# Hyperbolic graph network layer with distance filters and pairwise attention

A Trainium2 kernel in raw Bass, and a series of changes to it. Each change is traced through the code, then its result is given.

The kernel works on 64 tiles of 128 node rows in groups of eight tiles. The bodies `prepare`, `between` and `finish` run as two interleaved chains of four turns each, and each chain owns four PSUM banks and its own SBUF buffers. A `step` waits for the chain semaphore to count every earlier step, so the steps of one chain are serial across engines. Side work and DMA transfers wait for the steps before them and for any counts attached to them, and count on their own semaphores ("side", "load", "late", "store"); a later step waits for them only where `beside()`, `stored()` or `through` attaches the full count. `filter_stage` and `attend_stage` are separate per-engine programs with their own semaphores.

## The inputs

The reference program's inputs, by name, type and shape:

~~~text
x: float32 [128, 64, 128]
adj: float32 [128, 64, 64]
L0_gnn_W1: float32 [128, 64]
L0_gnn_b1: float32 [128]
L0_gnn_W2: float32 [128, 128]
L0_gnn_b2: float32 [128]
L0_gnn_Wa: float32 [128, 128]
L0_gnn_Wd1: float32 [128, 128]
L0_gnn_bd1: float32 [128]
L0_gnn_Wd2: float32 [128, 128]
L0_gnn_bd2: float32 [128]
L1_gnn_W: float32 [128, 128]
L1_gnn_b_lin: float32 [128]
L1_gnn_att_w1: float32 [128, 256]
L1_gnn_att_b1: float32 [128]
L1_gnn_att_w2: float32 [1, 128]
L1_gnn_att_b2: float32 [1]
L1_gnn_mlp_w1: float32 [128, 256]
L1_gnn_mlp_b1: float32 [128]
L1_gnn_mlp_w2: float32 [128, 128]
L1_gnn_mlp_b2: float32 [128]
L2_gnn_W: float32 [128, 128]
L2_gnn_b: float32 [128]
L3_gnn_W_msg: float32 [256, 128]
L3_gnn_W_upd: float32 [256, 128]
~~~

## The kernel

This version passes the check below. Parts that the changes do not touch are left out, as marked.

~~~python
from contextlib import ExitStack
import concourse.bass as bass
import numpy as np
from concourse import mybir
F32 = mybir.dt.float32
I32 = mybir.dt.int32
ALU = mybir.AluOpType
ACT = mybir.ActivationFunctionType
AX = mybir.AxisListType.X
P = 128
GRAPHS, NODES = 128, 64
NG = 64
CUTOFF = 5.0
TILES = GRAPHS // 2
PAIRS = NODES * NODES
BANK = 512
BLOCK = 16
BLOCKS = NODES // BLOCK
GT = 8
GROUPS = TILES // GT
GB = GT * P // BANK
CHAINS = 8 // (2 * GB)
LN2 = float(np.log(2.0))
OFFSETS = np.linspace(0.0, CUTOFF, NG, dtype=np.float32)
COEFF = float(np.float32(-0.5) / ((OFFSETS[1] - OFFSETS[0]) * (OFFSETS[1] - OFFSETS[0])))
MIN_NORM = 1e-15
MAX_NORM = 1.0 - 0.004
ONE_LESS = 1.0 - 1e-7
SMALL_SQ = 1.0 / 64
LN_EPS = 1e-5
class Chain:
    def __init__(self, nc, sem, name):
        self.nc, self.sem, self.done = nc, sem(name), 0
        self.signals = {kind: sem(name + "_" + kind) for kind in ("load", "late", "store", "side")}
        self.signalled = {kind: 0 for kind in self.signals}
        self.first = []
        self.steps, self.per_turn = None, None
    def put(self, engine, emit, kind=None, at=0, first=None):
        at += self.done
        for s, count in [(self.sem, at)] * bool(at) + [(self.signals[k], n) for k, n in first]:
            engine.wait_ge(s, count)
        if kind is None:
            emit().then_inc(self.sem, 1)
        else:
            emit(self.signals[kind])
    def step(self, engine, emit):
        first, self.first = self.first, []
        if self.steps is None:
            self.put(engine, emit, first=first)
            self.done += 1
        else:
            self.steps.append((engine, emit, None, self.count, first))
            self.count += 1
    def beside(self, kind, engine, emit, signals):
        if self.steps is None:
            self.put(engine, emit, kind, first=self.first)
        else:
            self.steps.append((engine, emit, kind, self.count, self.first))
        self.signalled[kind] += signals
    def side(self, engine, emit, after=False):
        kept = self.first
        if after:
            self.through("side")
        self.beside("side", engine, lambda s: emit().then_inc(s, 1), 1)
        self.first = kept
    def transfer(self, kind, pairs):
        self.beside(kind, self.nc.sync, lambda s: [self.nc.sync.dma_start(dst, src).then_inc(s, 16)
                                                   for dst, src in pairs], 16 * len(pairs))
    def through(self, kind):
        self.first = self.first + [(kind, self.signalled[kind])]
    def write(self, body, turn, n):
        before = dict(self.signalled)
        self.steps, self.count = [], 0
        body(turn, n)
        steps, self.steps = self.steps, None
        self.per_turn = {kind: self.signalled[kind] - before[kind] for kind in before}
        self.signalled = before
        return steps
def loop_together(turns, chains, body):
    for turn in range(turns):
        lists = [c.write(body, turn, n) for n, c in enumerate(chains)]
        for steps in zip(*lists):
            for c, (engine, emit, kind, at, first) in zip(chains, steps):
                c.put(engine, emit, kind, at, first)
        for c in chains:
            c.done += c.count
            for kind in c.signalled:
                c.signalled[kind] += c.per_turn[kind]
def build(nc, t, out):
    V, A, PE, GP, SP = nc.vector, nc.scalar, nc.tensor, nc.gpsimd, nc.sync
    ctx = ExitStack()
    with ctx:
        def sem(name):
            return ctx.enter_context(nc.semaphore(name))
        def sb(name, shape, dt=F32, where=ctx):
            return where.enter_context(nc.sbuf_tensor(name, shape, dt))
        def dram(name, shape):
            return nc.dram_tensor(name, shape, F32, kind="Internal").ap()
        PS = ctx.enter_context(nc.psum_tensor("PS", [P, 8, BANK], F32))
        def tiles(ap):
            return ap.rearrange("(t p) d -> p t d", p=P)
# ... lines 102 to 115 left out
        def v(emit): cur[0].step(V, emit)
        def a(emit): cur[0].step(A, emit)
        def pe(emit): cur[0].step(PE, emit)
        def gp(emit): cur[0].step(GP, emit)
        def together(body):
            def one(turn, n):
                cur[0], cur[1] = chains[n], n
                body(turn * CHAINS + n, n)
            loop_together(GROUPS // CHAINS, chains, one)
            cur[0], cur[1] = chains[0], 0
            for c in chains:
                c.through("side")
                if c.signalled["store"]:
                    c.through("store")
                c.step(SP, lambda: SP.nop())
        def load(pairs):
            cur[0].transfer("load", pairs)
            cur[0].through("load")
        def store(pairs): cur[0].transfer("store", pairs)
        def stored(): cur[0].through("store")
        def beside(): cur[0].through("side")
        def const(name, shape):
            return sb(name, shape)
        W = {n: const("w_" + n, [P, P]) for n in
# ... lines 140 to 166 left out
        def column(ap):
            return ap.rearrange("(p o) -> p o", o=1)
        def across(ap):
            return ap.rearrange("(o n) -> o n", o=1).broadcast_to([P, ap.shape[0]])
# ... lines 171 to 196 left out
        v(lambda: V.tensor_scalar(cols["off"][:], cols["off"][:], -CUTOFF, 1.0 / (NG - 1), ALU.mult, ALU.mult))
        v(lambda: V.tensor_scalar(cols["att_b2"][:], cols["att_b2"][:], 0.5, None, ALU.mult))
        pe(lambda: PE.transpose(PS[:, 0, 0:P], W["Wmsg_s"][:], ident[:]))
        pe(lambda: PE.transpose(PS[:, 1, 0:P], W["Wmsg_r"][:], ident[:]))
# ... lines 201 to 211 left out
        v(lambda: V.tensor_tensor(rows["bd2"][:], rows["bd2"][:], PS[:, 3, 0:P], ALU.add))
        def ts(o, i, s1, op0, s2=None, op1=None):
            if op1 is None:
                v(lambda: V.tensor_scalar(o, i, s1, None, op0))
            else:
                v(lambda: V.tensor_scalar(o, i, s1, s2, op0, op1))
        def tt(o, x, y, op):
            v(lambda: V.tensor_tensor(o, x, y, op))
        def stt(o, x, s, y, op0, op1):
            v(lambda: V.scalar_tensor_tensor(o, x, s, y, op0, op1))
        def recip(o, i):
            v(lambda: V.reciprocal(o, i))
        def act(o, i, f, scale=1.0, bias=0.0):
            a(lambda: A.activation(o, i, f, bias=bias, scale=scale))
        def rsum(o, i):
            v(lambda: V.tensor_reduce(o, i, AX, ALU.add))
        def series(o, q):
            ts(o, q, 1.0 / 11, ALU.mult)
            for d in (9, 7, 5, 3):
                stt(o, o, 1.0 / d, q, ALU.add, ALU.mult)
            ts(o, o, 1.0, ALU.add)
        def artanh_over(o, q, z, ratio, m, w):
            act(w, ratio, ACT.Ln)
            ts(m, z, 0.1, ALU.max)
            recip(m, m)
            stt(w, w, 0.5, m, ALU.mult, ALU.mult)
            series(o, q)
            tt(w, w, o, ALU.subtract)
            ts(m, q, SMALL_SQ, ALU.is_ge)
            tt(w, w, m, ALU.mult)
            tt(o, o, w, ALU.add)
        def artanh(o, z, q, ratio, m, w):
            ts(m, z, -1.0, ALU.mult, 1.0, ALU.add)
            recip(m, m)
            stt(ratio, z, 1.0, m, ALU.add, ALU.mult)
            tt(q, z, z, ALU.mult)
            artanh_over(o, q, z, ratio, m, w)
            tt(o, o, z, ALU.mult)
        with ExitStack() as c0:
            sq = sb("sq0", [P, P], where=c0)
            tt(sq[:], rows["hb"][:], rows["hb"][:], ALU.mult)
            rsum(tmpc[:, 0:1], sq[:])
            act(tmpc[:, 1:2], tmpc[:, 0:1], ACT.Sqrt)
            ts(tmpc[:, 1:2], tmpc[:, 1:2], MIN_NORM, ALU.max)
# ... lines 256 to 260 left out
            tt(sq[:], rows["hb"][:], rows["hb"][:], ALU.mult)
            rsum(cols["hb2"][:], sq[:])
            tt(sq[:], W["WT"][:], rows["hb"][:], ALU.mult)
            rsum(cols["wh"][:], sq[:])
            for mean, full in ((cols["wd2m"], W["Wd2T"]), (cols["bd2m"], rows["bd2"])):
                rsum(mean[:], full[:])
                ts(mean[:], mean[:], 1.0 / P, ALU.mult)
                ts(full[:], full[:], mean[:], ALU.subtract)
            chains[0].through("late")
            tt(ad[:], ad[:], ad[:], ALU.mult)
            store([(adj_sq, ad[:])])
        def bc(col):
            return col.unsqueeze(2).broadcast_to([P, GT, P])
        def brow(row):
            return row[:].unsqueeze(1).broadcast_to([P, GT, P])
        def flat(buf):
            return buf[:].rearrange("p t d -> p (t d)")
        def S(n):
            return smalls[cur[1]][:, n, :]
        def place(n, width=P):
            first = (2 * cur[1] + n) * GB
            return PS[:, first:first + GB * width // P, :].rearrange("p b (t d) -> p (b t) d", d=width)
        def columns(n):
            return place(n).rearrange("p t d -> p (t d)")
        def centred(X, XC):
            rsum(S(0), X[:])
            ts(S(0), S(0), 1.0 / P, ALU.mult)
            tt(XC[:], X[:], bc(S(0)), ALU.subtract)
        def over_deviation(o, sums):
            ts(o, sums, 1.0 / P, ALU.mult, LN_EPS, ALU.add)
            act(o, o, ACT.Sqrt)
            recip(o, o)
        def each_tile(emit):
            v(lambda: [emit(k) for k in range(GT)][-1])
        def dot_rows(o, x, y, out, least=None):
            s, op = (1.0, ALU.mult) if least is None else (least, ALU.max)
            each_tile(lambda k: V.scalar_tensor_tensor(out[:, k, :], x[:, k, :], s, y[:, k, :], op, ALU.mult,
                                                       accum_out=o[:, k:k + 1]))
        def scaled_sum(out, x, scale, y, sums=None):
            each_tile(lambda k: V.scalar_tensor_tensor(out[:, k, :], x[:, k, :], scale[:, k:k + 1], y[:, k, :],
                                                       ALU.mult, ALU.add,
                                                       accum_out=None if sums is None else sums[:, k:k + 1]))
        def spread(o, X, SQ, minus=None):
            a(lambda: [A.activation(SQ[:, k, :], X[:, k, :], ACT.Square,
                                    bias=0.0 if minus is None else minus[:, k:k + 1],
                                    accum_out=o[:, k:k + 1]) for k in range(GT)][-1])
        def turn_tiles(SRC, n, DST, beside=False, f=ACT.Copy):
            to = place(n)
            def go():
                for k in range(GT):
                    last = PE.transpose(to[:, k, :], SRC[:, k, :], ident[:])
                return last
            if beside:
                copy, sums = flat(DST), columns(n)
                cur[0].side(PE, go, after=True)
                cur[0].side(A, lambda: A.activation(copy, sums, f), after=True)
                return
            pe(go)
            act(flat(DST), columns(n), f)
        def wide(at, parts, beside=False):
            to = columns(at)
            def go():
                for c in range(GB):
                    for n, (w, cols_of) in enumerate(parts):
                        last = PE.matmul(to[:, c * BANK:(c + 1) * BANK], w, cols_of(c),
                                         start=n == 0, stop=n == len(parts) - 1)
                return last
            if beside:
                cur[0].side(PE, go, after=True)
            else:
                pe(go)
        def half(buf):
            return lambda c: flat(buf)[:, c * BANK:(c + 1) * BANK]
        def per_tile(n, lhs, rhs, width=P, more=None):
            region = place(n, width)
            def go():
                for k in range(GT):
                    last = PE.matmul(region[:, k, :], lhs(k), rhs(k), start=True, stop=True)
                    if more is not None:
                        last = PE.matmul(more[0][:, k:k + 1], lhs(k), more[1], start=True, stop=True)
                return last
            pe(go)
            return region
        def side(o, x, y, op):
            cur[0].side(GP, lambda: GP.tensor_tensor(o, x, y, op))
        def buffers(names, tag, where, width=P):
            return [[sb(f"{n}{tag}{c}", [P, GT, width], where=where) for n in names] for c in range(CHAINS)]
        with ExitStack() as c1:
            bufs = buffers(("X", "XC", "SQ", "H", "HT"), "1", c1)
            def prepare(g, n):
                X, XC, SQ, H, HT = bufs[n]
                nodes = bass.ds(g * GT, GT)
                stored()
                load([(X[:], x_in[:, nodes, :])])
                centred(X, XC)
                v(lambda: V.tensor_copy(mean_all[:, nodes], smalls[n][:, 0, :]))
                store([(tiles(xc_d)[:, nodes, :], XC[:])])
                spread(S(1), XC, SQ)
                over_deviation(S(1), S(1))
                beside()
                stt(H[:], XC[:], 0.0, bc(S(1)), ALU.max, ALU.mult)
                turn_tiles(H, 0, HT, beside=True)
                wide(1, [(W["WaT"][:], half(HT))], beside=True)
                rf, sums = rfT[:, bass.ds(g * (GT * P), GT * P)], columns(1)
                cur[0].side(A, lambda: A.activation(rf, sums, ACT.Copy), after=True)
            for c in chains:
                c.side(SP, lambda: SP.nop())
            for c in chains[1:]:
                c.step(SP, lambda: SP.nop())
            together(prepare)
        early.close()
        nc.all_engine_barrier()
        yT = sb("yT", [P, TILES * P])
        with ExitStack() as c2:
            filter_stage(nc, c2, PS, adj_pairs, adj_sq, rfT, yT, W1two, W["W2T"], cols)
        nc.all_engine_barrier()
        U = big[:, 0:TILES * NODES].rearrange("p (t j) -> p t j", j=NODES)
        VT = big[:, TILES * NODES:2 * TILES * NODES].rearrange("p (t j) -> p t j", j=NODES)
        VP = sb("VP", [P, TILES, NODES])
        with ExitStack() as c3:
            bufs = buffers(("X", "XC", "SQ", "H", "HT", "MX"), "3", c3)
            pair_bufs = buffers(("y2", "a1", "den", "n1", "q", "z", "m", "w", "T", "oy", "oy2", "om"), "q", c3, NODES)
            def own_rows(u, b, i):
                return own_d.rearrange("(t b) i u n d -> b i u n t d", b=2)[b, i, u]
            def between(g, n):
                X, XC, SQ, H, HT, MX = bufs[n]
                y2, a1, den, n1, q, z, m, w, T, oy, oy2, om = (x[:] for x in pair_bufs[n])
                nodes = bass.ds(g * GT, GT)
                spare = PS[:, 2 * GB * cur[1], 0:GT]
                stored()
                cur[0].transfer("late", [(X[:], tiles(xc_d)[:, nodes, :])])
                to = columns(0)
                pe(lambda: [PE.matmul(to[:, c * BANK:(c + 1) * BANK], W["Wd1T"][:],
                                      yT[:, bass.ds(g * (GT * P) + c * BANK, BANK)],
                                      start=True, stop=True) for c in range(GB)][-1])
                act(flat(HT), columns(0), ACT.Softplus, bias=cols["bd1"][:])
                cur[0].through("late")
                side(X[:], X[:], brow(rows["bd2"]), ALU.add)
                y3 = per_tile(1, lambda k: HT[:, k, :], lambda k: W["Wd2T"][:], more=(spare, cols["wd2m"][:]))
                beside()
                tt(XC[:], y3, X[:], ALU.add)
                v(lambda: V.scalar_tensor_tensor(mean_all[:, nodes], spare, cols["bd2m"][:], mean_all[:, nodes],
                                                 ALU.add, ALU.add))
                store([(tiles(x1_d)[:, nodes, :], XC[:])])
                turn_tiles(XC, 0, HT, f=ACT.Relu)
                mx = per_tile(1, lambda k: HT[:, k, :], lambda k: W["WT"][:], more=(spare, cols["wh"][:]))
                act(MX[:], mx, ACT.Copy)
                spread(S(3), MX, SQ)
                spread(S(1), XC, SQ)
                over_deviation(S(1), S(1))
                dot_rows(S(2), XC, XC, SQ, least=0.0)
                tt(S(4), spare, S(1), ALU.mult)
                tt(S(0), S(1), S(1), ALU.mult)
                tt(S(2), S(2), S(0), ALU.mult)
                tt(S(3), S(3), S(0), ALU.mult)
                act(S(5), S(2), ACT.Sqrt)
                act(S(6), S(3), ACT.Sqrt)
                ts(S(5), S(5), MIN_NORM, ALU.max)
                ts(S(6), S(6), MIN_NORM, ALU.max)
                ts(S(7), S(5), ONE_LESS, ALU.min)
                artanh(S(8), S(7), S(9), S(10), S(11), S(12))
                recip(S(13), S(5))
                recip(S(14), S(6))
                tt(S(8), S(8), S(13), ALU.mult)
                tt(S(8), S(8), S(6), ALU.mult)
                act(S(8), S(8), ACT.Tanh)
                ts(S(8), S(8), MAX_NORM, ALU.min)
                tt(S(8), S(8), S(14), ALU.mult)
                tt(S(15), S(8), S(8), ALU.mult)
# ... lines 430 to 437 left out
                stt(S(16), S(16), cols["hb2"][:], S(8), ALU.add, ALU.mult)
                tt(S(16), S(16), S(17), ALU.mult)
                tt(S(18), S(16), S(3), ALU.mult)
                tt(S(22), S(15), S(4), ALU.mult)
                stt(S(18), S(22), 2.0, S(18), ALU.mult, ALU.add)
                tt(S(18), S(18), S(16), ALU.mult)
                tt(S(22), S(15), S(15), ALU.mult)
                stt(S(18), S(22), cols["hb2"][:], S(18), ALU.mult, ALU.add)
                ts(S(18), S(18), 0.0, ALU.max)
                act(S(19), S(18), ACT.Sqrt)
                ts(S(19), S(19), MIN_NORM, ALU.max)
                recip(S(19), S(19))
                ts(S(19), S(19), MAX_NORM, ALU.mult, 1.0, ALU.min)
                tt(S(15), S(15), S(19), ALU.mult)
                side(SQ[:], brow(rows["hb"]), bc(S(15)), ALU.mult)
                tt(S(16), S(16), S(19), ALU.mult)
                tt(S(16), S(16), S(1), ALU.mult)
                tt(H[:], MX[:], bc(S(16)), ALU.mult)
                x2, x2_1 = S(20), S(21)
                tt(S(19), S(19), S(19), ALU.mult)
                tt(x2, S(18), S(19), ALU.mult)
                beside()
                tt(H[:], H[:], SQ[:], ALU.add)
                turn_tiles(H, 0, HT, beside=True)
                v(lambda: V.tensor_copy(x2_all[:, nodes], x2))
                ts(x2_1, x2, -1.0, ALU.mult, 1.0, ALU.add)
                ts(S(22), x2, -2.0, ALU.mult, 1.0, ALU.add)
                tt(S(23), S(22), x2, ALU.add)
                tt(S(23), x2_1, S(23), ALU.subtract)
                tt(S(24), x2, x2, ALU.mult)
                tt(S(24), S(24), S(22), ALU.add)
                recip(S(24), S(24))
                tt(S(23), S(23), S(24), ALU.mult)
                tt(S(24), S(23), S(23), ALU.mult)
                tt(S(24), S(24), x2, ALU.mult)
                series(S(25), S(24))
                tt(S(25), S(25), S(23), ALU.mult)
                tt(S(25), S(25), x2_1, ALU.mult)
                cs = S(25)
                v(lambda: V.tensor_copy(cs_all[:, nodes], cs))
                beside()
                act(MX[:], HT[:], ACT.Square)
                first = 2 * GB * cur[1]
                def dots():
                    for k in range(GT):
                        for b in range(2):
                            ri = slice(b * NODES, (b + 1) * NODES)
                            cj = slice(k * NODES, (k + 1) * NODES)
                            PE.matmul(PS[ri, first, cj], HT[:, k, ri], HT[:, k, ri], start=True, stop=True)
                            last = PE.matmul(PS[ri, first + 1, cj], ones[:], MX[:, k, ri], start=True, stop=True)
                    return last
                pe(dots)
                G = PS[:, first, 0:GT * NODES].rearrange("p (t j) -> p t j", j=NODES)
                Y2 = PS[:, first + 1, 0:GT * NODES].rearrange("p (t j) -> p t j", j=NODES)
                def of_i(col):
                    return col.unsqueeze(2).broadcast_to([P, GT, NODES])
                act(y2, Y2, ACT.Copy)
                side(den, y2, of_i(x2), ALU.mult)
                act(a1, G, ACT.Copy, scale=-2.0, bias=1.0)
                side(n1, a1, y2, ALU.add)
                act(oy, Y2, ACT.Copy, scale=-1.0, bias=1.0)
                side(m, oy, of_i(x2_1), ALU.mult)
                r = per_tile(0, lambda k: HT[:, k, :], lambda k: WrlT[:], 2 * P)
                stored()
                act(XC[:], r[:, :, 0:P], ACT.Copy)
                tt(SQ[:], r[:, :, P:2 * P], bc(cs), ALU.mult)
                store([(tiles(h_d)[:, nodes, :], H[:]), (tiles(hw_d)[:, nodes, :], XC[:])]
                      + [(own_rows(u, b, i)[:, nodes, :], buf[b * NODES + i * BLOCK:b * NODES + (i + 1) * BLOCK])
                         for u, buf in enumerate((XC, SQ)) for b in range(2) for i in range(BLOCKS)])
                beside()
                tt(den, den, a1, ALU.add)
                ts(den, den, MIN_NORM, ALU.max)
                side(oy2, oy, oy, ALU.mult)
                recip(den, den)
                tt(q, n1, of_i(x2_1), ALU.subtract)
                side(om, m, den, ALU.mult)
                stt(q, q, 0.0, den, ALU.max, ALU.mult)
                act(z, q, ACT.Sqrt)
                act(w, z, ACT.Ln, bias=1.0)
                beside()
                act(om, om, ACT.Ln)
                ts(z, z, 0.1, ALU.max)
# ... lines 520 to 527 left out
                tt(T, T, den, ALU.mult)
                side(VT[:, nodes, :], oy2, T, ALU.mult)
                tt(m, T, of_i(x2_1), ALU.mult)
                side(VP[:, nodes, :], m, of_i(x2_1), ALU.mult)
                stt(U[:, nodes, :], m, -1.0, n1, ALU.mult, ALU.mult)
            together(between)
# ... lines 534 to 537 left out
        with ExitStack() as c5:
            bufs = buffers(("X", "XC", "SQ", "H", "ST", "UU", "AV", "AB", "ABT"), "5", c5)
            pair_bufs = buffers(("at", "am", "tm", "dg"), "p", c5, NODES)
            for c in range(CHAINS):
# ... lines 542 to 544 left out
            def two_blocks(buf):
                return [(slice(0, NODES), buf[0:NODES, :, 0:NODES]), (slice(NODES, P), buf[NODES:P, :, NODES:P])]
            def finish(g, n):
                X, XC, SQ, H, ST, UU, AV, AB, ABT = bufs[n]
                at, am, tm, dg = pair_bufs[n]
                nodes = bass.ds(g * GT, GT)
                cur[0].transfer("load", [(at[:], tiles(att_d)[:, nodes, :]), (am[:], adj_rows[:, nodes, :]),
                                         (tm[:], adjT_rows[:, nodes, :]), (H[:], tiles(h_d)[:, nodes, :])])
                stored()
                cur[0].transfer("late", [(X[:], tiles(x1_d)[:, nodes, :])]
                                + [(blk, adj_rows[r, nodes, :]) for r, blk in two_blocks(AB)]
                                + [(blk, adjT_rows[r, nodes, :]) for r, blk in two_blocks(ABT)])
                cur[0].through("load")
                side(UU[:], H[:], bc(cs_all[:, nodes]), ALU.mult)
                turn_tiles(UU, 1, SQ, beside=True)
                ts(at[:], at[:], 0.5, ALU.mult, 0.5, ALU.add)
                rsum(S(25), am[:])
                tt(am[:], am[:], at[:], ALU.mult)
                tt(at[:], am[:], U[:, nodes, :], ALU.mult)
                beside()
                rsum(S(0), at[:])
                side(dg[:], same[:].unsqueeze(1).broadcast_to([P, GT, NODES]),
                     S(0).unsqueeze(2).broadcast_to([P, GT, NODES]), ALU.mult)
                tt(am[:], am[:], VP[:, nodes, :], ALU.mult)
                beside()
                for r, blk in two_blocks(AV):
                    tt(blk, am[r, :, :], dg[r, :, :], ALU.add)
                turn_tiles(AV, 0, XC)
                beside()
                sup = per_tile(1, lambda k: H[:, k, :], lambda k: XC[:, k, :])
                act(ST[:], sup, ACT.Copy)
                side(UU[:], UU[:], brow(rows["mlp_b2"]), ALU.add)
                wide(1, [(W["Wm1LT"][:], half(SQ)), (W["Wm1RT"][:], half(ST))])
                act(flat(ST), columns(1), ACT.Silu, bias=cols["mlp_b1"][:])
                z2 = per_tile(0, lambda k: ST[:, k, :], lambda k: W["Wm2T"][:])
                beside()
                tt(UU[:], z2, UU[:], ALU.add)
                side(XC[:], H[:], UU[:], ALU.mult)
                spread(S(1), UU, SQ)
                x2 = x2_all[:, nodes]
                ts(S(4), x2, -1.0, ALU.mult, 1.0, ALU.add)
                act(S(5), S(1), ACT.Sqrt)
                ts(S(5), S(5), MIN_NORM, ALU.max)
                ts(S(6), S(4), MIN_NORM, ALU.max)
                recip(S(6), S(6))
                tt(S(6), S(6), S(5), ALU.mult)
                act(S(6), S(6), ACT.Tanh)
                recip(S(7), S(5))
                tt(S(6), S(6), S(7), ALU.mult)
                tt(S(8), S(6), S(6), ALU.mult)
                tt(S(8), S(8), S(1), ALU.mult)
                beside()
                rsum(S(2), XC[:])
                tt(S(9), S(6), S(2), ALU.mult)
                ts(S(9), S(9), 2.0, ALU.mult, 1.0, ALU.add)
                tt(S(10), S(8), x2, ALU.mult)
                tt(S(10), S(10), S(9), ALU.add)
                ts(S(10), S(10), MIN_NORM, ALU.max)
                recip(S(10), S(10))
                tt(S(4), S(4), S(6), ALU.mult)
                tt(S(4), S(4), S(10), ALU.mult)
                tt(S(9), S(9), S(8), ALU.add)
                tt(S(9), S(9), S(10), ALU.mult)
                tt(S(11), S(9), x2, ALU.mult)
                tt(S(12), S(4), S(2), ALU.mult)
                stt(S(11), S(12), 2.0, S(11), ALU.mult, ALU.add)
                tt(S(11), S(11), S(9), ALU.mult)
                tt(S(12), S(4), S(4), ALU.mult)
                tt(S(12), S(12), S(1), ALU.mult)
                tt(S(11), S(11), S(12), ALU.add)
                ts(S(11), S(11), 0.0, ALU.max)
                act(S(12), S(11), ACT.Sqrt)
                ts(S(13), S(12), MIN_NORM, ALU.max)
                recip(S(14), S(13))
                ts(S(14), S(14), MAX_NORM, ALU.mult, 1.0, ALU.min)
                tt(S(15), S(13), S(14), ALU.mult)
                ts(S(15), S(15), MIN_NORM, ALU.max)
                ts(S(16), S(15), ONE_LESS, ALU.min)
                artanh(S(17), S(16), S(18), S(19), S(20), S(21))
                recip(S(15), S(15))
                tt(S(17), S(17), S(15), ALU.mult)
                tt(S(17), S(17), S(14), ALU.mult)
                tt(S(4), S(4), S(17), ALU.mult)
                side(UU[:], UU[:], bc(S(4)), ALU.mult)
                tt(S(9), S(9), S(17), ALU.mult)
                tt(H[:], H[:], bc(S(9)), ALU.mult)
                beside()
                tt(H[:], H[:], UU[:], ALU.add)
                act(H[:], H[:], ACT.Silu)
                spread(S(22), H, SQ)
                act(S(23), S(22), ACT.Sqrt)
                ts(S(23), S(23), MIN_NORM, ALU.max)
                recip(S(24), S(23))
                act(S(23), S(23), ACT.Tanh)
                ts(S(23), S(23), MAX_NORM, ALU.min)
                tt(S(23), S(23), S(24), ALU.mult)
                cur[0].through("late")
                scaled_sum(X, H, S(23), X, sums=S(0))
                ts(S(0), S(0), -1.0 / P, ALU.mult)
                spread(S(1), X, SQ, S(0))
                over_deviation(S(1), S(1))
                ts(S(25), S(25), 1e-8, ALU.add)
                act(S(25), S(25), ACT.Sqrt)
                recip(S(25), S(25))
                tt(S(1), S(1), S(25), ALU.mult)
                tt(S(0), S(0), S(1), ALU.mult)
                small = smalls[cur[1]]
                a(lambda: [A.activation(H[:, k, :], X[:, k, :], ACT.Relu, scale=small[:, 1, k:k + 1],
                                        bias=small[:, 0, k:k + 1]) for k in range(GT)][-1])
                side(X[:], X[:], brow(rows["L2_b"]), ALU.add)
                sup = per_tile(0, lambda k: H[:, k, :], lambda k: ABT[:, k, :])
                act(ST[:], sup, ACT.Copy)
                y = per_tile(1, lambda k: ST[:, k, :], lambda k: W["Wg"][:])
                beside()
                scaled_sum(X, y, S(25), X, sums=S(0))
                ts(S(0), S(0), -1.0 / P, ALU.mult)
                spread(S(1), X, SQ, S(0))
                over_deviation(S(1), S(1))
                tt(S(0), S(0), S(1), ALU.mult)
                a(lambda: [A.activation(H[:, k, :], X[:, k, :], ACT.Relu, scale=small[:, 1, k:k + 1],
                                        bias=small[:, 0, k:k + 1]) for k in range(GT)][-1])
                side(X[:], X[:], bc(mean_all[:, nodes]), ALU.add)
                turn_tiles(H, 0, UU)
                rsum(S(26), tm[:])
                ts(S(27), S(26), 0.0, ALU.is_gt)
                ts(S(26), S(26), 1.0, ALU.max)
                recip(S(26), S(26))
                tt(S(26), S(26), S(27), ALU.mult)
                y = per_tile(0, lambda k: UU[:, k, :], lambda k: W3[:, 0:2 * P], 2 * P)
                act(XC[:], y[:, :, 0:P], ACT.Copy)
                beside()
                tt(X[:], y[:, :, P:2 * P], X[:], ALU.add)
                y = per_tile(0, lambda k: UU[:, k, :], lambda k: W3[:, 2 * P:3 * P])
                tt(SQ[:], y, bc(S(27)), ALU.mult)
                side(X[:], X[:], SQ[:], ALU.add)
                y = per_tile(1, lambda k: AB[:, k, :], lambda k: XC[:, k, :])
                tt(H[:], y, bc(S(26)), ALU.mult)
                beside()
                tt(X[:], X[:], H[:], ALU.add)
                store([(x_out[:, nodes, :], X[:])])
            together(finish)
        nc.all_engine_barrier()
CHUNK = 1024
QUARTERS = PAIRS // CHUNK
N_CHUNKS = TILES * 2 * QUARTERS
HALF = PAIRS // 2
H_BUFS, GATE_BUFS, PR_BUFS = 6, 3, 2
POSTS_BEHIND = 4
POSTS_AFTER = (1, 2, 3, 2)
SQUARES_AFTER = (0, 1)
GAUSS_AFTER = 2
G_BUFS = 3
def filter_stage(nc, own, PS, adj_pairs, adj_sq, rfT, yT, W1two, W2T, cols):
    V, A, PE, GP, SP = nc.vector, nc.scalar, nc.tensor, nc.gpsimd, nc.sync
    def sem(name):
        return own.enter_context(nc.semaphore(name))
    def sb(name, shape):
        return own.enter_context(nc.sbuf_tensor(name, shape, F32))
    G = [sb(f"f_gauss{n}", [P, PAIRS]) for n in range(G_BUFS)]
    A2 = [[sb(f"f_sq{h}{b}", [P, HALF]) for b in range(2)] for h in range(2)]
    H = [sb(f"f_h{n}", [P, CHUNK]) for n in range(H_BUFS)]
    GATE = [sb(f"f_gate{n}", [P, CHUNK]) for n in range(GATE_BUFS)]
    PR = [sb(f"f_prod{n}", [P, CHUNK]) for n in range(PR_BUFS)]
# ... lines 708 to 711 left out
    def place(c):
        return c // 8, (c % 8) // 2, c % 2
    def pre(b):
        return PS[:, 2 * b:2 * b + 2, :].rearrange("p b n -> p (b n)")
    def post(c):
        return PS[:, 4 + 2 * (c % 2):6 + 2 * (c % 2), :].rearrange("p b n -> p (b n)")
    def sp_program():
        def load_adj(tile):
            if tile >= G_BUFS:
                SP.wait_ge(s_pre, (tile - G_BUFS + 1) * 8)
            for b in range(2):
                SP.dma_start(G[tile % G_BUFS][b * NG:(b + 1) * NG, :],
                             adj_pairs[2 * tile + b:2 * tile + b + 1, :].broadcast_to([NG, PAIRS])
                             ).then_inc(s_adj[tile % G_BUFS], 16)
        def load_squares(tile, h, b):
            if tile >= 1:
                SP.wait_ge(s_gate, (tile - 1) * 8 + 4 * h + 2 + b + 1)
            row = adj_sq[2 * tile + b:2 * tile + b + 1, h * HALF:(h + 1) * HALF]
            SP.dma_start(A2[h][b][:], row.broadcast_to([P, HALF])).then_inc(s_sq[h][b], 16)
# ... lines 731 to 738 left out
    def act_program():
        def half_of(tile, h):
            return G[tile % G_BUFS][:, h * HALF:(h + 1) * HALF]
        def squares(tile, h):
            if h == 0:
                A.wait_ge(s_adj[tile % G_BUFS], (tile // G_BUFS + 1) * 32)
            A.activation(half_of(tile, h), half_of(tile, h), ACT.Square, bias=cols["off"][:]).then_inc(s_diff, 1)
        def gauss(tile):
            for h in range(2):
                A.wait_ge(s_diff, 2 * tile + h + 1)
                A.activation(half_of(tile, h), half_of(tile, h), ACT.Exp, scale=COEFF).then_inc(s_gauss, 1)
# ... lines 750 to 752 left out
        for c in range(N_CHUNKS):
            tile, q, b = place(c)
            A.wait_ge(s_pre, c + 1)
            if c >= H_BUFS:
                A.wait_ge(s_post, c - H_BUFS + 1)
            A.activation(H[c % H_BUFS][:], pre(b), ACT.Softplus, bias=cols["b1"][:]).then_inc(s_ssp, 1)
            if b == 1 and tile + 1 < TILES:
                if q in SQUARES_AFTER:
# ... lines 761 to 776 left out
        def messages(c):
            PE.wait_ge(s_ssp, c + 1)
            if c >= 2:
                PE.wait_ge(s_prod, c - 1)
            for n in range(2):
                last = PE.matmul(PS[:, 4 + 2 * (c % 2) + n, :], W2T[:], H[c % H_BUFS][:, n * BANK:(n + 1) * BANK],
                                 start=True, stop=True)
            last.then_inc(s_post, 1)
# ... lines 785 to 795 left out
    def by_pair(ap):
        return ap.rearrange("p (i j) -> p i j", j=NODES)
    def gp_program():
        for c in range(N_CHUNKS):
            tile, q, b = place(c)
            h = q // 2
            GP.wait_ge(s_sq[h][b], (tile + 1) * 16)
            if c >= GATE_BUFS:
                GP.wait_ge(s_prod, c - GATE_BUFS + 1)
            node = tile * P + b * NODES
            rf = rfT[:, node:node + NODES].unsqueeze(1).broadcast_to([P, CHUNK // NODES, NODES])
            squares = A2[h][b][:, (q % 2) * CHUNK:(q % 2 + 1) * CHUNK]
            GP.tensor_tensor(by_pair(GATE[c % GATE_BUFS][:]), rf, by_pair(squares), ALU.mult).then_inc(s_gate, 1)
    def dve_program():
        def total(c):
            tile, q, b = place(c)
            first = tile * P + b * NODES + q * (CHUNK // NODES)
            V.wait_ge(s_prod, c + 1)
            V.tensor_reduce(yT[:, first:first + CHUNK // NODES], by_pair(PR[c % PR_BUFS][:]), AX,
                            ALU.add).then_inc(s_sum, 1)
# ... lines 816 to 830 left out
DT = 8
DOT_GROUPS = TILES // DT
SETS = TILES * 4
TILE_PAIRS = 2 * PAIRS // 4
SLOTS, SI_BUFS = 3, 4
def attend_stage(nc, own, PS, hw_d, own_d, att_d, U, VT, jmask, imask, w2sel, cols):
    V, A, PE, GP, SP = nc.vector, nc.scalar, nc.tensor, nc.gpsimd, nc.sync
    def sem(name):
        return own.enter_context(nc.semaphore(name))
    def sb(name, shape):
        return own.enter_context(nc.sbuf_tensor(name, shape, F32))
    HW = [sb(f"a_hw{n}", [P, P]) for n in range(2)]
    OWN = [sb(f"a_own{n}", [P, BLOCKS, P]) for n in range(2)]
    USRC = sb("a_u", [P, TILES, BLOCKS, NODES // 2])
    VD = [sb(f"a_vd{n}", [P, TILE_PAIRS]) for n in range(2)]
    UD = [sb(f"a_ud{n}", [P, TILE_PAIRS]) for n in range(2)]
    SI = [sb(f"a_silu{n}", [P, CHUNK]) for n in range(SI_BUFS)]
    ATT = [sb(f"a_att{n}", [P, BANK]) for n in range(2)]
    Z = 7
# ... lines 850 to 853 left out
    def before(engine, s, count):
        if count > 0:
            engine.wait_ge(s, count)
    def rows_of(c):
        return slice(32 * c, 32 * c + 32)
    def sp_program():
        def load_u(g):
            SP.wait_ge(s_ones, g + 1)
            for c in range(4):
                b, j = c // 2, c % 2
                for i in range(BLOCKS):
                    SP.dma_start(USRC[32 * c:32 * c + BLOCK, g * DT:(g + 1) * DT, i, :],
                                 U[b * NODES + i * BLOCK:b * NODES + (i + 1) * BLOCK, g * DT:(g + 1) * DT,
                                   j * 32:j * 32 + 32]).then_inc(s_u[g % 2], 16)
        def load_rows(tile):
            before(SP, s_pair, (tile - 1) * 8)
            n = tile % 2
            SP.dma_start(HW[n][:], hw_d[tile * P:(tile + 1) * P, :]).then_inc(s_rows[n], 16)
            for c in range(4):
                SP.dma_start(OWN[n][rows_of(c), :, :],
                             own_d[2 * tile + c // 2].rearrange("i u n d -> (u n) i d")).then_inc(s_rows[n], 16)
        def store_att(g):
            SP.wait_ge(s_tanh, g + 1)
            for c in range(4):
                b, j = c // 2, c % 2
                for i in range(BLOCKS):
                    rows = 32 * c + DT * i
                    SP.dma_start(att_out[b, i, j, g * DT:(g + 1) * DT],
                                 ATT[g % 2][rows:rows + DT, :].rearrange("p (n m) -> p n m", m=NODES // 2)
                                 ).then_inc(s_out[g % 2], 16)
# ... lines 884 to 906 left out
    def dve_program():
        for tile in range(TILES):
            n = tile % 2
            before(V, s_pair, (tile - 1) * 8)
            shape = [P, NODES, 32]
            V.tensor_tensor(VD[n][:].rearrange("p (i m) -> p i m", m=32),
                            VT[:, tile, :].unsqueeze(2).broadcast_to(shape),
                            jmask[:].unsqueeze(1).broadcast_to(shape), ALU.mult).then_inc(s_vd, 1)
    def pe_program():
        def bank(s, c):
            return PS[:, 2 * ((2 * s + c // 2) % SLOTS) + c % 2, :]
# ... lines 918 to 951 left out
    def act_program():
        def attention(g):
            A.wait_ge(s_dot, (g + 1) * 4 * DT)
            before(A, s_out[g % 2], g // 2 * 16 * 16)
            A.activation(ATT[g % 2][:], PS[:, Z, :], ACT.Tanh, scale=0.5, bias=cols["att_b2"][:]).then_inc(s_tanh, 1)
        for p in range(2 * SETS):
            slot = 2 * (p % SLOTS)
            A.wait_ge(s_pair, p + 1)
            before(A, s_dot, (p - SI_BUFS) // 2 + 1)
            A.activation(SI[p % SI_BUFS][:], PS[:, slot:slot + 2, :].rearrange("p b n -> p (b n)"), ACT.Silu,
                         bias=cols["att_b1"][:]).then_inc(s_silu, 1)
            if p % (8 * DT) == 1 and p > 1:
                attention(p // (8 * DT) - 1)
# ... lines 965 to 972 left out
def kernel(**inputs):
# ... lines 974 to 987 left out
    t = {n: nc.dram_tensor("in_" + n, a.shape, _mybir.dt.from_np(a.dtype), kind="ExternalInput").ap()
         for n, a in arrays.items()}
    out = nc.dram_tensor("out_x", arrays["x"].shape, _mybir.dt.float32, kind="ExternalOutput").ap()
# ... lines 991 to 994 left out
~~~

## The check

Each version is built for the chip and then run in the instruction-level simulator with its race detector on. The run must end, and the outputs must be finite and agree with the reference within bounds. A version can fail by a data race (a PSUM bank conflict among them), a semaphore race, a deadlock, NaN or inf, wrong values, a read of memory that it has not written, or a refusal by the build. The simulator fills memory that was never written with NaN and refuses most reads of bytes that still belong to an earlier tile.

## Change 1, to the kernel above

~~~diff
--- before.py
+++ after.py
@@ -675,12 +675,9 @@
                 beside()
                 tt(X[:], y[:, :, P:2 * P], X[:], ALU.add)
                 y = per_tile(0, lambda k: UU[:, k, :], lambda k: W3[:, 2 * P:3 * P])
-                tt(SQ[:], y, bc(S(27)), ALU.mult)
-                side(X[:], X[:], SQ[:], ALU.add)
+                scaled_sum(X, y, S(27), X)
                 y = per_tile(1, lambda k: AB[:, k, :], lambda k: XC[:, k, :])
-                tt(H[:], y, bc(S(26)), ALU.mult)
-                beside()
-                tt(X[:], X[:], H[:], ALU.add)
+                scaled_sum(X, y, S(26), X)
                 store([(x_out[:, nodes, :], X[:])])
             together(finish)
         nc.all_engine_barrier()
~~~

In `finish`, the last two scaled products are no longer put in `SQ` and `H` and then added to `X`; `scaled_sum` now accumulates each from PSUM into `X` in place. Two things are to be checked: whether GpSimd's addition of `mean_all` to `X` is complete before VectorE first rewrites `X`, and whether each in-place pass over `X` is complete before the next pass or the store reads it.

`side(X[:], X[:], bc(mean_all[:, nodes]), ALU.add)` is the ninth "side" increment of a `finish` turn. With s the count at the turn's start, the `beside()` ahead of `tt(X[:], y[:, :, P:2 * P], X[:], ALU.add)` attaches a wait for s+9. Nine single increments must all have landed, so GpSimd has finished with `X` when VectorE first rewrites it. No side work follows in the turn.

After that `tt` come four steps: `per_tile(0, ...)`, a `scaled_sum`, `per_tile(1, ...)`, a `scaled_sum`. Each waits for the chain count of all steps before it. A `scaled_sum` issues eight VectorE instructions and increments on the eighth; the Trainium skill, "PSUM — Partial Sum Buffer", says that VectorE's queue is strict FIFO, so that increment covers all eight. Each instruction reads `y` from PSUM and reads and writes its own slice `X[:, k, :]`, so none reads another's result. The store's DMA carries the chain count after the second `scaled_sum`, so it reads the finished `X`.

Verdict: it passes the check.

Result: the version passed the check.

## Change 2, on top of change 1

~~~diff
--- before.py
+++ after.py
@@ -355,7 +355,7 @@
                 centred(X, XC)
                 v(lambda: V.tensor_copy(mean_all[:, nodes], smalls[n][:, 0, :]))
                 store([(tiles(xc_d)[:, nodes, :], XC[:])])
-                spread(S(1), XC, SQ)
+                dot_rows(S(1), XC, XC, SQ)
                 over_deviation(S(1), S(1))
                 beside()
                 stt(H[:], XC[:], 0.0, bc(S(1)), ALU.max, ALU.mult)
@@ -405,10 +405,10 @@
                 turn_tiles(XC, 0, HT, f=ACT.Relu)
                 mx = per_tile(1, lambda k: HT[:, k, :], lambda k: W["WT"][:], more=(spare, cols["wh"][:]))
                 act(MX[:], mx, ACT.Copy)
-                spread(S(3), MX, SQ)
-                spread(S(1), XC, SQ)
+                dot_rows(S(1), XC, XC, SQ)
                 over_deviation(S(1), S(1))
                 dot_rows(S(2), XC, XC, SQ, least=0.0)
+                dot_rows(S(3), MX, MX, SQ)
                 tt(S(4), spare, S(1), ALU.mult)
                 tt(S(0), S(1), S(1), ALU.mult)
                 tt(S(2), S(2), S(0), ALU.mult)
@@ -452,12 +452,11 @@
                 side(SQ[:], brow(rows["hb"]), bc(S(15)), ALU.mult)
                 tt(S(16), S(16), S(19), ALU.mult)
                 tt(S(16), S(16), S(1), ALU.mult)
-                tt(H[:], MX[:], bc(S(16)), ALU.mult)
                 x2, x2_1 = S(20), S(21)
                 tt(S(19), S(19), S(19), ALU.mult)
                 tt(x2, S(18), S(19), ALU.mult)
                 beside()
-                tt(H[:], H[:], SQ[:], ALU.add)
+                scaled_sum(H, MX, S(16), SQ)
                 turn_tiles(H, 0, HT, beside=True)
                 v(lambda: V.tensor_copy(x2_all[:, nodes], x2))
                 ts(x2_1, x2, -1.0, ALU.mult, 1.0, ALU.add)
@@ -579,8 +578,8 @@
                 z2 = per_tile(0, lambda k: ST[:, k, :], lambda k: W["Wm2T"][:])
                 beside()
                 tt(UU[:], z2, UU[:], ALU.add)
-                side(XC[:], H[:], UU[:], ALU.mult)
-                spread(S(1), UU, SQ)
+                dot_rows(S(1), UU, UU, SQ)
+                dot_rows(S(2), H, UU, SQ)
                 x2 = x2_all[:, nodes]
                 ts(S(4), x2, -1.0, ALU.mult, 1.0, ALU.add)
                 act(S(5), S(1), ACT.Sqrt)
@@ -593,8 +592,6 @@
                 tt(S(6), S(6), S(7), ALU.mult)
                 tt(S(8), S(6), S(6), ALU.mult)
                 tt(S(8), S(8), S(1), ALU.mult)
-                beside()
-                rsum(S(2), XC[:])
                 tt(S(9), S(6), S(2), ALU.mult)
                 ts(S(9), S(9), 2.0, ALU.mult, 1.0, ALU.add)
                 tt(S(10), S(8), x2, ALU.mult)
@@ -627,11 +624,10 @@
                 tt(S(4), S(4), S(17), ALU.mult)
                 side(UU[:], UU[:], bc(S(4)), ALU.mult)
                 tt(S(9), S(9), S(17), ALU.mult)
-                tt(H[:], H[:], bc(S(9)), ALU.mult)
-                beside()
-                tt(H[:], H[:], UU[:], ALU.add)
+                beside()
+                scaled_sum(H, H, S(9), UU)
                 act(H[:], H[:], ACT.Silu)
-                spread(S(22), H, SQ)
+                dot_rows(S(22), H, H, SQ)
                 act(S(23), S(22), ACT.Sqrt)
                 ts(S(23), S(23), MIN_NORM, ALU.max)
                 recip(S(24), S(23))
~~~

The change moves several sums of squares and one row product to VectorE through `dot_rows`, and merges two scale-and-add pairs on `H` into `scaled_sum`. Two things are to be checked: whether every reader and writer of `SQ` is ordered against its new use as `dot_rows` scratch, and whether `SQ` and `UU`, written by GpSimd, are complete when each `scaled_sum` reads them.

In `prepare`, `SQ` is touched only by `dot_rows`, a chain step. In `between`, the previous turn's store list reads `SQ` through `own_rows`; `stored()` at the head of the turn puts the full "store" count on the first matmul step, and the three `dot_rows` are later steps. GpSimd's `side(SQ[:], brow(rows["hb"]), bc(S(15)), ALU.mult)` carries a chain count that includes them. In `finish`, ScalarE's copy into `SQ` is awaited by the `beside()` before the `AV` step, and `wide` reads `SQ` in a step of its own; both precede every `dot_rows`. All printed uses of `SQ` are ordered.

In `between`, `beside()` stands directly ahead of `scaled_sum(H, MX, S(16), SQ)` and waits for the whole "side" count written so far, GpSimd's product included. In `finish`, the product `side(UU[:], UU[:], bc(S(4)), ALU.mult)` is now the turn's sixth increment. The `beside()` ahead of `scaled_sum(H, H, S(9), UU)` waits for s+6, with s the count at the turn's start, so all six have landed and `UU` is complete.

Verdict: it passes the check.

Result: the version passed the check.

## Change 3, to the kernel above

~~~diff
--- before.py
+++ after.py
@@ -452,7 +452,6 @@
                 side(SQ[:], brow(rows["hb"]), bc(S(15)), ALU.mult)
                 tt(S(16), S(16), S(19), ALU.mult)
                 tt(S(16), S(16), S(1), ALU.mult)
-                tt(H[:], MX[:], bc(S(16)), ALU.mult)
                 x2, x2_1 = S(20), S(21)
                 tt(S(19), S(19), S(19), ALU.mult)
                 tt(x2, S(18), S(19), ALU.mult)
~~~

The change deletes the step in `between` that writes the product of `MX` and `S(16)` into `H`. Two things are to be checked: whether GpSimd's product in `SQ` is complete when the addition into `H` reads it, and whether `H` holds that turn's scaled `MX` when the same addition reads it.

GpSimd writes `SQ` in `side(SQ[:], brow(rows["hb"]), bc(S(15)), ALU.mult)`, which adds one to "side". The `beside()` ahead of `tt(H[:], H[:], SQ[:], ALU.add)` waits for the full count with that increment in it, so `SQ` is complete when the addition reads it.

`S(16)` gets its last factor in `tt(S(16), S(16), S(1), ALU.mult)`. From that line to the addition the steps write only `S(19)` and `x2`, which is `S(20)`. The product of `MX` and the finished `S(16)` is therefore never put in `H`, and the addition takes `H` itself as its first operand.

In the first turn chain 0's `H` is a buffer opened under `c3`, after the `with` of `c2` has released the buffers of `filter_stage`. The deleted line was what gave `H` its content before this read. The addition now reads bytes left from an earlier owner, which the check refuses. On a chip the sum would also be wrong: leftover bytes plus `SQ`, and in later turns the previous turn's `H` plus `SQ`.

Verdict: it reads memory that it has not written, or goes out of bounds.

Result: the version read memory that it had not written, or went out of bounds.

~~~text
RuntimeError: Attempt to read data for sbuf tensor H30 (id: 89) accessed memory that's potentially conflicting with
  - f_gauss1 (line 701, 
~~~

## Change 4, on top of change 2

~~~diff
--- before.py
+++ after.py
@@ -300,9 +300,9 @@
             each_tile(lambda k: V.scalar_tensor_tensor(out[:, k, :], x[:, k, :], scale[:, k:k + 1], y[:, k, :],
                                                        ALU.mult, ALU.add,
                                                        accum_out=None if sums is None else sums[:, k:k + 1]))
-        def spread(o, X, SQ, minus=None):
-            a(lambda: [A.activation(SQ[:, k, :], X[:, k, :], ACT.Square,
-                                    bias=0.0 if minus is None else minus[:, k:k + 1],
+        def spread(o, X, SQ, mean):
+            minus = mean
+            a(lambda: [A.activation(SQ[:, k, :], X[:, k, :], ACT.Square, bias=minus[:, k:k + 1],
                                     accum_out=o[:, k:k + 1]) for k in range(GT)][-1])
         def turn_tiles(SRC, n, DST, beside=False, f=ACT.Copy):
             to = place(n)
@@ -560,7 +560,6 @@
                 rsum(S(25), am[:])
                 tt(am[:], am[:], at[:], ALU.mult)
                 tt(at[:], am[:], U[:, nodes, :], ALU.mult)
-                beside()
                 rsum(S(0), at[:])
                 side(dg[:], same[:].unsqueeze(1).broadcast_to([P, GT, NODES]),
                      S(0).unsqueeze(2).broadcast_to([P, GT, NODES]), ALU.mult)
~~~

The change makes the mean a required argument of `spread` and deletes the `beside()` ahead of `rsum(S(0), at[:])` in `finish`. Two things are to be checked: whether the "side" count on which ScalarE's copy into `SQ` waits can be reached only after TensorE's transposes of `UU`, and whether every remaining call of `spread` passes a mean.

Let the "side" count be s when a `finish` turn starts. GpSimd's product into `UU` raises it to s+1. `turn_tiles(UU, 1, SQ, beside=True)` makes TensorE wait for s+1 and add one, then ScalarE wait for s+2 and copy `place(1)` into `SQ`. GpSimd's `dg` product is the fourth increment. With `beside()` gone, `rsum(S(0), at[:])` waits for no step of the turn but the four VectorE steps before it, none of which waits for "side", and `dg` waits only for the chain count up to that `rsum`. On GpSimd `dg` stands behind the `UU` product, but no wait places it behind TensorE's transposes.

So the order `UU` (s+1), `dg` (s+2), with the transposes still running, is allowed. ScalarE's wait for s+2 is then met by GpSimd's increment, and it copies PSUM that TensorE has not finished. The count cannot tell the two increments apart, which is a race on the chain's "side" semaphore.

The printed calls of `spread` that remain are the two `spread(S(1), X, SQ, S(0))` in `finish`, and both pass a mean.

Verdict: it fails with a semaphore race.

Result: the version failed with a semaphore race.

~~~text
SemaphoreRace: Pool (I-21596) increments semaphore 104:chain_0_side from 64 to 65 and is not ordered after Activation (I-21565)'s wait for it >= 63, which can be met by PE (I-21548) (incremented it to 63) and also by this update: on hardware the wait may pass after either.
~~~

## Change 5, to the kernel above

~~~diff
--- before.py
+++ after.py
@@ -561,7 +561,6 @@
                 rsum(S(25), am[:])
                 tt(am[:], am[:], at[:], ALU.mult)
                 tt(at[:], am[:], U[:, nodes, :], ALU.mult)
-                beside()
                 rsum(S(0), at[:])
                 side(dg[:], same[:].unsqueeze(1).broadcast_to([P, GT, NODES]),
                      S(0).unsqueeze(2).broadcast_to([P, GT, NODES]), ALU.mult)
~~~

The change deletes the `beside()` ahead of `rsum(S(0), at[:])` in `finish`, so that step no longer waits for the chain's side work. Two things are to be checked: whether `SQ` is complete before `wide` reads it, and whether GpSimd's increment for `dg` can never stand in for TensorE's in the "side" count that ScalarE's copy into `SQ` awaits.

Four increments of "side" are written in `finish` before `AV`: GpSimd's product into `UU`, TensorE's transposes, ScalarE's copy into `SQ`, and GpSimd's `dg`. The remaining `beside()`, after `tt(am[:], am[:], VP[:, nodes, :], ALU.mult)`, makes the `AV` step wait for s+4, with s the count at the turn's start. All four are needed to reach it, so ScalarE's copy has ended before the later step `wide` reads `SQ`.

Inside the copy, `side(..., after=True)` makes ScalarE wait for s+2, meant as `UU` plus the transposes. `rsum(S(0), at[:])` now carries only the chain count of the steps before it, in this turn all VectorE's, and `dg` follows as soon as that `rsum` is done. GpSimd may thus take the count from s+1 to s+2 while TensorE is still transposing `UU`. ScalarE's wait passes on the wrong increment and it copies unfinished PSUM into `SQ`. No line orders `dg` after ScalarE's wait, so the "side" semaphore has two possible sources for one awaited value, and the version is racy there.

Verdict: it fails with a semaphore race.

Result: the version failed with a semaphore race.

~~~text
SemaphoreRace: Pool (I-21556) increments semaphore 104:chain_0_side from 64 to 65 and is not ordered after Activation (I-21525)'s wait for it >= 63, which can be met by PE (I-21508) (incremented it to 63) and also by this update: on hardware the wait may pass after either.
~~~

## Change 6, to the kernel above

~~~diff
--- before.py
+++ after.py
@@ -627,11 +627,10 @@
                 tt(S(4), S(4), S(17), ALU.mult)
                 side(UU[:], UU[:], bc(S(4)), ALU.mult)
                 tt(S(9), S(9), S(17), ALU.mult)
-                tt(H[:], H[:], bc(S(9)), ALU.mult)
-                beside()
-                tt(H[:], H[:], UU[:], ALU.add)
+                beside()
+                scaled_sum(H, H, S(9), UU)
                 act(H[:], H[:], ACT.Silu)
-                spread(S(22), H, SQ)
+                dot_rows(S(22), H, H, SQ)
                 act(S(23), S(22), ACT.Sqrt)
                 ts(S(23), S(23), MIN_NORM, ALU.max)
                 recip(S(24), S(23))
~~~

In `finish`, the scaling of `H` and the addition of `UU` become one in-place `scaled_sum`, and the later sum of squares of `H` moves from `spread` to `dot_rows`. Two things are to be checked: whether GpSimd's product in `UU` is complete before `scaled_sum` reads it, and whether `dot_rows` leaves the full sums in `S(22)` with `SQ` free as its scratch.

`side(UU[:], UU[:], bc(S(4)), ALU.mult)` is the seventh "side" increment of a `finish` turn. The `beside()` that follows `tt(S(9), S(9), S(17), ALU.mult)` attaches a wait for s+7 to `scaled_sum(H, H, S(9), UU)`, s being the count at the turn's start, so GpSimd's product is complete. GpSimd's earlier read of `H`, in `side(XC[:], H[:], UU[:], ALU.mult)`, was awaited by the `beside()` before `rsum(S(2), XC[:])`, so `H` may be rewritten in place, each instruction on its own slice `H[:, k, :]`.

`dot_rows(S(22), H, H, SQ)` issues eight VectorE instructions; each multiplies 128 columns of `H` by themselves and puts the sum in its own column through `accum_out`. Only the eighth increments. By the Trainium skill, "PSUM — Partial Sum Buffer", VectorE's queue is strict FIFO, and the square root waits for that increment, so `S(22)` holds eight full sums. `SQ` was last read by `wide` and last written by `spread(S(1), UU, SQ)`, both earlier steps of the same chain, so it is free as scratch.

Verdict: it passes the check.

Result: the version passed the check.

## Change 7, on top of change 2

~~~diff
--- before.py
+++ after.py
@@ -300,9 +300,9 @@
             each_tile(lambda k: V.scalar_tensor_tensor(out[:, k, :], x[:, k, :], scale[:, k:k + 1], y[:, k, :],
                                                        ALU.mult, ALU.add,
                                                        accum_out=None if sums is None else sums[:, k:k + 1]))
-        def spread(o, X, SQ, minus=None):
-            a(lambda: [A.activation(SQ[:, k, :], X[:, k, :], ACT.Square,
-                                    bias=0.0 if minus is None else minus[:, k:k + 1],
+        def spread(o, X, SQ, mean):
+            minus = mean
+            a(lambda: [A.activation(SQ[:, k, :], X[:, k, :], ACT.Square, bias=minus[:, k:k + 1],
                                     accum_out=o[:, k:k + 1]) for k in range(GT)][-1])
         def turn_tiles(SRC, n, DST, beside=False, f=ACT.Copy):
             to = place(n)
@@ -497,7 +497,6 @@
                 act(oy, Y2, ACT.Copy, scale=-1.0, bias=1.0)
                 side(m, oy, of_i(x2_1), ALU.mult)
                 r = per_tile(0, lambda k: HT[:, k, :], lambda k: WrlT[:], 2 * P)
-                stored()
                 act(XC[:], r[:, :, 0:P], ACT.Copy)
                 tt(SQ[:], r[:, :, P:2 * P], bc(cs), ALU.mult)
                 store([(tiles(h_d)[:, nodes, :], H[:]), (tiles(hw_d)[:, nodes, :], XC[:])]
@@ -560,7 +559,6 @@
                 rsum(S(25), am[:])
                 tt(am[:], am[:], at[:], ALU.mult)
                 tt(at[:], am[:], U[:, nodes, :], ALU.mult)
-                beside()
                 rsum(S(0), at[:])
                 side(dg[:], same[:].unsqueeze(1).broadcast_to([P, GT, NODES]),
                      S(0).unsqueeze(2).broadcast_to([P, GT, NODES]), ALU.mult)
~~~

The change makes `spread`'s mean required, deletes `stored()` ahead of the copy into `XC` in `between`, and deletes `beside()` ahead of `rsum(S(0), at[:])` in `finish`. Two things are to be checked: whether the store of `XC` to `x1_d` has finished before ScalarE rewrites `XC`, and whether the "side" count awaited by the copy into `SQ` implies that TensorE's transposes are done.

In `between`, `store([(tiles(x1_d)[:, nodes, :], XC[:])])` starts a DMA that reads `XC`. With the "store" count at s when the turn starts, its completion raises the count to s+16. The `stored()` at the head of the turn was written before this transfer and asks only for s. A transfer goes through `beside`, so it adds nothing to the chain semaphore.

`act(XC[:], r[:, :, 0:P], ACT.Copy)` now waits for the chain count alone. That count covers TensorE, VectorE and ScalarE steps, but not the DMA, and no wait for s+16 stands in front of the write. ScalarE may overwrite `XC` while the DMA is still reading it for `x1_d`, from which `finish` later loads `X`. This is a data race on chain 0's `XC` in the first turn.

The second place is broken too: without `beside()`, GpSimd's `dg` increment can stand in for TensorE's in the count that the copy into `SQ` awaits. That lies in `finish`, which runs after `between`, so `XC` is met first.

Verdict: it fails with a data race.

Result: the version failed with a data race.

~~~text
RaceCondition: Single-core race (core 0)
WRITE(XC30) without proper synchronization with prior op READ(XC30) that updates chain_0_store to 96, but this WRITE only waited on chain_0_store >= 80. The prior op is SDMA packets on HWDGE queue of SP (qSPDynamicHW) engines 0,1,2,3,4,5,6,7,8,9,10,11,12,13,14,15 (#432 on engine 0).
Prior Instruction I-11569 :  SP DMACopy wait:S[chain_0]>=90 out=[dt.float32@x1_d_set:[[128, 128], [16384, 8], [1, 128]]] in=[dt.float32@XC30_set:[[1024, 128], [128, 8], [1, 128]]] queue=qSPDynamicHW mode=Copy oob_is_err=True cce_op=AluOpType.bypass single_packet=False ant_dge_precooked=True  update:S[chain_0_store]+=16
[cut]
~~~

## Change 8, on top of change 2

~~~diff
--- before.py
+++ after.py
@@ -300,9 +300,9 @@
             each_tile(lambda k: V.scalar_tensor_tensor(out[:, k, :], x[:, k, :], scale[:, k:k + 1], y[:, k, :],
                                                        ALU.mult, ALU.add,
                                                        accum_out=None if sums is None else sums[:, k:k + 1]))
-        def spread(o, X, SQ, minus=None):
-            a(lambda: [A.activation(SQ[:, k, :], X[:, k, :], ACT.Square,
-                                    bias=0.0 if minus is None else minus[:, k:k + 1],
+        def spread(o, X, SQ, mean):
+            minus = mean
+            a(lambda: [A.activation(SQ[:, k, :], X[:, k, :], ACT.Square, bias=minus[:, k:k + 1],
                                     accum_out=o[:, k:k + 1]) for k in range(GT)][-1])
         def turn_tiles(SRC, n, DST, beside=False, f=ACT.Copy):
             to = place(n)
@@ -456,7 +456,7 @@
                 tt(S(19), S(19), S(19), ALU.mult)
                 tt(x2, S(18), S(19), ALU.mult)
                 beside()
-                scaled_sum(H, MX, S(16), SQ)
+                tt(H[:], H[:], SQ[:], ALU.add)
                 turn_tiles(H, 0, HT, beside=True)
                 v(lambda: V.tensor_copy(x2_all[:, nodes], x2))
                 ts(x2_1, x2, -1.0, ALU.mult, 1.0, ALU.add)
~~~

The change makes the mean a required argument of `spread` and, in `between`, replaces the `scaled_sum` into `H` with a plain addition of `SQ` to `H`. Two things are to be checked: whether `H` holds that turn's product of `MX` and `S(16)` when the addition reads it, and whether every remaining call of `spread` passes a mean.

In the version it starts from, `scaled_sum(H, MX, S(16), SQ)` formed `H` from `MX`, `S(16)` and `SQ` without reading `H`. The new `tt(H[:], H[:], SQ[:], ALU.add)` reads `H`. `S(16)` is finished by `tt(S(16), S(16), S(1), ALU.mult)`, and from there to the addition the steps write only `S(19)` and `x2`, so the product of `MX` and `S(16)` is nowhere put in `H`.

In the first turn chain 0's `H` is a buffer opened under `c3`, after `c2` has given back the buffers of `filter_stage`. The addition is thus handed bytes of an earlier owner as its first operand, and the check refuses such a read. A chip would add `SQ` to leftover data, and in later turns to the previous turn's `H`, so the values would be wrong there as well.

The second place holds: the printed calls of `spread` that remain are the two `spread(S(1), X, SQ, S(0))` in `finish`, whose fourth argument becomes `mean`.

Verdict: it reads memory that it has not written, or goes out of bounds.

Result: the version read memory that it had not written, or went out of bounds.

~~~text
RuntimeError: Attempt to read data for sbuf tensor H30 (id: 89) accessed memory that's potentially conflicting with
  - f_gauss1 (line 695, 
~~~
